# A change to a kernel

A Trainium2 kernel in Tile. Each change is traced through the code before it is run; then its result is given, and at the end why.

## The inputs

From the reference program:

~~~python
kernel_name = 'mk_seq_preln_d1_jaxref_r4_d8db09'
~~~

The reference program's inputs, by name, type and shape:

~~~text
L0_attn_x: float32 [8, 1024, 512]
L0_attn_W_to_kv: float32 [128, 512]
L0_attn_W_compress: float32 [64, 128]
L0_attn_ln_gamma: float32 [64]
L0_attn_ln_beta: float32 [64]
L0_attn_W_q_comp: float32 [64, 64]
L0_attn_W_kv_comp: float32 [128, 64]
L0_attn_W_comp2lat: float32 [128, 64]
L0_attn_W_out_res: float32 [512, 128]
L0_attn_b_out_res: float32 [512]
L0_ffn_W1: float32 [2048, 512]
L0_ffn_W2: float32 [512, 2048]
L0_ffn_W3: float32 [2048, 512]
~~~

## The kernel

This version passes the check below. Lines that stand in the diff are not repeated here, as marked.

~~~python
from contextlib import ExitStack
import numpy as np
import concourse.bass as bass
# ... lines 4 to 10 stand in the diff
AF = mybir.ActivationFunctionType
ALU = mybir.AluOpType
# ... lines 13 to 23 stand in the diff
    tc: tile.TileContext,
    x: bass.AP,
    wkv: bass.AP,
    wcT: bass.AP,
    wqkT: bass.AP,
    wv2: bass.AP,
    gam2: bass.AP,
    bet: bass.AP,
    wc2l: bass.AP,
    woutT: bass.AP,
    bout: bass.AP,
    w1t: bass.AP,
    w3t: bass.AP,
    w2t: bass.AP,
    cosd: bass.AP,
    sind: bass.AP,
    maskd: bass.AP,
    hadd: bass.AP,
    out: bass.AP,
):
# ... lines 44 to 310 stand in the diff
        OS = sp.tile([128, 512], F16, tag="QS", name=f"OS{g}", bufs=2)
# ... lines 312 to 427 stand in the diff
        0.133352146, 0.100000001, 0.0749894157, 0.0562341288, 0.0421696492, 0.0316227786,
        0.0237137359, 0.0177827943, 0.0133352149, 0.00999999978, 0.00749894232, 0.00562341325,
        0.00421696482, 0.00316227786, 0.00237137382, 0.00177827943, 0.00133352145, 0.00100000005,
        0.000749894185, 0.000562341302, 0.000421696488, 0.000316227786, 0.000237137385,
        0.00017782794, 0.00013335215], dtype=np.float32)
    fr = (inv[:, None] * np.arange(T, dtype=np.float32)[None, :]).astype(np.float32)
    fr = np.tile(fr.astype(np.float64), (4, 1))
    cos, sin = np.cos(fr).astype(np.float32), np.sin(fr).astype(np.float32)
    mask = np.where(np.arange(128)[None, :] > np.arange(128)[:, None],
                    np.float32(-1e37), np.float32(0)).astype(np.float32)
    h = np.ones((1, 1), np.float32)
    while h.shape[0] < 128:
        h = np.block([[h, h], [h, -h]])
    return cos, sin, mask, h.astype(np.float32)
def kernel(**inputs):
    import concourse.bacc as bacc
    from concourse.bass_utils import run_bass_kernel_spmd
    i = {k.replace("L0_", ""): np.asarray(v) for k, v in inputs.items()}
    wq, wkvc = i["attn_W_q_comp"], i["attn_W_kv_comp"]
    wk, wv = wkvc[0:64], wkvc[64:128]
    perm = np.r_[32:64, 0:32]
    plain = np.concatenate([wq, wk], 0).T
    rot = np.concatenate([wq[perm], wk[perm]], 0).T
    wqkT = np.stack([plain, rot], 1)
    gam = i["attn_ln_gamma"].reshape(64, 1)
    def blocks(w):
        return w.reshape(16, 128, 4, 128).transpose(0, 3, 2, 1).reshape(2048, 512)
    cos, sin, mask, had = _consts()
    arrs = {
        "x": i["attn_x"].reshape(8192, 512),
        "wkv": i["attn_W_to_kv"],
        "wcT": i["attn_W_compress"].T,
        "wqkT": np.concatenate([wqkT, wqkT], 0),
        "wv2": np.concatenate([wv, wv], 1),
        "gam2": np.concatenate([gam, gam], 0),
        "bet": i["attn_ln_beta"].reshape(64, 1),
        "wc2l": i["attn_W_comp2lat"],
        "woutT": i["attn_W_out_res"].T,
        "bout": i["attn_b_out_res"],
        "w1t": blocks(i["ffn_W1"]),
        "w3t": blocks(i["ffn_W3"]),
        "w2t": i["ffn_W2"].T,
        "cosd": cos,
        "sind": sin,
        "maskd": mask,
        "hadd": had,
    }
    arrs = {k: np.ascontiguousarray(v) for k, v in arrs.items()}
    nc = bacc.Bacc("TRN2", target_bir_lowering=False, num_devices=1, dynamic_dma_scratch_size=256)
    args = [nc.dram_tensor(k, v.shape, F32, kind="ExternalInput").ap() for k, v in arrs.items()]
    args.append(nc.dram_tensor("out", (8192, 512), F32, kind="ExternalOutput").ap())
    with tile.TileContext(nc) as tc:
        tile_latent_attn__then__fwht_ffn(tc, *args)
    r = run_bass_kernel_spmd(nc, [arrs], core_ids=[0])
    return r.results[0]["out"].reshape(8, 1024, 512)
~~~

## The check

Each version is built for the chip and then run in the instruction-level simulator with its race detector on. The run must end, and the outputs must be finite and agree with the reference within bounds. A version can fail by a data race, a semaphore race, a deadlock, NaN or inf, wrong values, a read of memory that it has not written, or a refusal by the build. The simulator fills memory that was never written with NaN and refuses most reads of bytes that still belong to an earlier tile. Tile gives a tile its slot at its first write; tiles of one tag take their slots in the order in which the code first writes them, while other ready work may be reordered; a deadlock over slots is found when the kernel is built. The race detector takes semaphore waits and drains, with what follows from them, as order. Queue order serves between TensorE's matmuls and transposes, except in the row-tile case below; on another engine it does not order a compute instruction's write after an earlier compute instruction's read, whatever the distance. It also counts as data races, when nothing orders them, two engines on one PSUM bank and 32-partition quadrant, reads included; two matmuls from different row tiles of one tiling mode into one bank and quadrant; and two Pool instructions in which different Q7 cores both read or both write the same 16 partitions, the cores being counted from each operand's start partition. A wait on an engine's compute instruction covers its earlier compute instructions. Most reads of SBUF or PSUM bytes last written under another tensor's name are refused, padding included.

## Change 1, to the kernel above

~~~diff
--- before.py
+++ after.py
@@ -4,7 +4,6 @@
 import concourse.tile as tile
 from concourse import bass_isa, mybir
 from concourse._compat import with_exitstack
-from concourse.masks import make_identity
 F16 = mybir.dt.float16
 F32 = mybir.dt.float32
 I32 = mybir.dt.int32
@@ -13,11 +12,17 @@
 AX = mybir.AxisListType
 T = 1024
 D = 512
-NG = 16
+NB = 8
+NCH = 2
+NP = 8
 EPS = 1e-5
-CW = 16.0
+CW = 64.0
 HK = 2.0 ** -22 / (CW * CW)
 NSC = 16.0
+PRODS = {
+    "P1": (0, 0), "P2": (1, 2), "P3": (6, 12), "P4": (2, 10),
+    "P5": (3, 4), "P6": (4, 6), "P7": (5, 8),
+}
 @with_exitstack
 def tile_latent_attn__then__fwht_ffn(
     ctx: ExitStack,
@@ -44,267 +49,314 @@
     nc = tc.nc
     V, S, G, PE = nc.vector, nc.scalar, nc.gpsimd, nc.tensor
     const = ctx.enter_context(tc.tile_pool(name="const", bufs=1))
-    wp = ctx.enter_context(tc.tile_pool(name="wp", bufs=1))
     sp = ctx.enter_context(tc.tile_pool(name="sp", bufs=1))
-    mm = ctx.enter_context(tc.tile_pool(name="mm", bufs=4, space=bass.MemoryType.PSUM))
-    at = ctx.enter_context(tc.tile_pool(name="at", bufs=4, space=bass.MemoryType.PSUM))
+    ps = ctx.enter_context(tc.tile_pool(name="ps", bufs=1, space=bass.MemoryType.PSUM))
+    dr = ctx.enter_context(tc.tile_pool(name="dr", bufs=1, space=bass.MemoryType.DRAM))
+    def bank(name, which="at", shape=(128, 512), dt=F32):
+        return ps.tile(list(shape), dt, tag=which, name=name, bufs={"mm": 5, "at": 3}[which])
     def ftile(name):
-        return sp.tile([128, 512], F32, tag="f", name=name, bufs=7)
+        return sp.tile([128, 512], F32, tag="f", name=name, bufs=6)
+    def gtile(name):
+        return sp.tile([128, 512], F32, tag="ft", name=name, bufs=10)
+    def tmp(shape, name, dt=F32):
+        return sp.tile(shape, dt, tag="hid", name=name, bufs=16)
     def stile(shape, name, dt=F32):
         return sp.tile(shape, dt, tag="s", name=name, bufs=24)
-    def load(shape, src, name, dt=F32, tmp=False):
-        t = sp.tile(shape, dt, tag="f", name=name, bufs=7) if tmp else const.tile(shape, dt, name=name)
+    def hilo(name):
+        return sp.tile([128, 2, 512], F16, tag="sp", name=name, bufs=4)
+    def load(shape, src, name, keep=False):
+        t = const.tile(shape, F32, name=name) if keep else tmp(shape, name)
         nc.sync.dma_start(t, src)
         return t
     xt = {}
-    def load_x(g):
-        for i in range(4):
-            r = g * 512 + i * 128
-            xt[g, i] = sp.tile([128, D], F32, tag="xy", name=f"x{g}_{i}", bufs=9)
-            nc.sync.dma_start(xt[g, i], x[r : r + 128, :])
-    load_x(0)
-    ident = const.tile([128, 128], F16, name="ident")
-    make_identity(nc, ident)
-    wkv_sb = load([128, D], wkv, "wkv_sb", tmp=True)
-    wcT_sb = load([128, 64], wcT, "wcT_sb", tmp=True)
-    wqkT_sb = load([128, 2, 128], wqkT, "wqkT_sb", tmp=True)
-    wv2_sb = load([64, 128], wv2, "wv2_sb", tmp=True)
+    def load_x(b, half):
+        for i in range(4 * half, 4 * half + 4):
+            r = b * T + i * 128
+            xt[b, i] = sp.tile([128, D], F32, tag="xy", name=f"x{b}_{i}", bufs=16)
+            nc.sync.dma_start(xt[b, i], x[r : r + 128, :])
+    load_x(0, 0)
+    wkv_sb = load([128, D], wkv, "wkv_sb")
+    wcT_sb = load([128, 64], wcT, "wcT_sb")
+    wqkT_sb = load([128, 2, 128], wqkT, "wqkT_sb")
+    wv2_sb = load([64, 128], wv2, "wv2_sb")
     gam_sb = load([128, 1], gam2, "gam_sb")
     bet_sb = load([64, 1], bet, "bet_sb")
-    wc2l_sb = load([128, 64], wc2l, "wc2l_sb", tmp=True)
-    cos_sb = load([128, T], cosd, "cos_sb")
-    sin_sb = load([128, T], sind, "sin_sb")
-    mask_sb = load([128, 128], maskd, "mask_sb")
-    had_sb = load([128, 128], hadd, "had_sb")
+    wc2l_sb = load([128, 64], wc2l, "wc2l_sb")
+    load_x(0, 1)
+    wo = load([128, D], woutT, "wo")
+    bo = load([128, D], bout.partition_broadcast(128), "bo")
+    cos_sb = load([128, T], cosd, "cos_sb", True)
+    sin_sb = load([128, T], sind, "sin_sb", True)
+    mask_sb = load([128, 128], maskd, "mask_sb", True)
+    had_sb = load([128, 128], hadd, "had_sb", True)
     nhalf = const.tile([128, 4], F32, name="nhalf")
     V.memset(nhalf, -0.5)
+    phalf = const.tile([128, 2], F32, name="phalf")
+    V.memset(phalf, 0.5)
     ones = const.tile([128, 1], F32, name="ones")
     V.memset(ones, 1.0)
-    def pow2_scale(mx, c, name, n=1):
+    def pow2_scale(mx, c, name, n=1, root=False):
         red = stile([128, n], f"{name}_red")
         G.partition_all_reduce(red, mx, 128, bass_isa.ReduceOp.max)
-        V.tensor_scalar(red, red, 2.0 ** -30, None, ALU.max)
+        V.tensor_scalar(red, red, 2.0 ** -60 if root else 2.0 ** -30, None, ALU.max)
+        if root:
+            G.tensor_tensor(red, red, phalf[:, 0:n], ALU.pow)
         e = stile([128, n], f"{name}_e")
         V.tensor_scalar(e.bitcast(I32), red.bitcast(I32), 0x7F800000, None, ALU.bitwise_and)
         s = stile([128, n], f"{name}_s")
         V.reciprocal(s, e)
-        if c != 1.0:
-            V.tensor_scalar(s, s, c, None, ALU.mult)
+        V.tensor_scalar(s, s, c, None, ALU.mult)
         return e, s
     def absmax(dst, src):
         V.tensor_reduce(dst, src, AX.X, ALU.max, apply_absolute_value=True)
-    psA = at.tile([128, 256], F32, tag="at", name="psA")
-    for k in range(4):
-        PE.matmul(psA[:, k * 64 : k * 64 + 64], wkv_sb[:, k * 128 : k * 128 + 128], wcT_sb,
-                  start=True, stop=True)
-    mA = stile([128, 1], "mA")
-    absmax(mA, psA)
-    _, sA = pow2_scale(mA, 2.0 ** 13, "sA")
-    aH = const.tile([128, 256], F16, name="aH")
-    aL = const.tile([128, 256], F16, name="aL")
-    S.activation(aH, psA, AF.Copy, scale=sA)
-    V.scalar_tensor_tensor(aL, psA, sA, aH, ALU.mult, ALU.subtract)
-    epc = const.tile([128, 1], F32, name="epc")
-    V.tensor_tensor(epc, sA, sA, ALU.mult)
-    V.tensor_scalar(epc, epc, EPS * 65536.0, None, ALU.mult)
-    wg = ftile("wg")
-    wgv = wg[:, 0:256].rearrange("p (a b) -> p a b", a=2)
-    V.tensor_scalar(wg[:, 0:256], wqkT_sb.rearrange("p a b -> p (a b)"), gam_sb, None, ALU.mult)
-    V.tensor_scalar(wgv[:, 1, 0:32], wgv[:, 1, 0:32], -1.0, None, ALU.mult)
-    V.tensor_scalar(wgv[:, 1, 64:96], wgv[:, 1, 64:96], -1.0, None, ALU.mult)
-    wab = ftile("wab")
-    V.tensor_scalar(wab[:, 0:128], wgv[:, 0, :], 0.0, None, ALU.max)
-    V.tensor_scalar(wab[:, 128:256], wgv[:, 0, :], 0.0, None, ALU.min)
-    V.tensor_tensor(wab[:, 0:128], wab[:, 0:128], wab[:, 128:256], ALU.subtract)
-    wrn = ftile("wrn")
-    wrv = wrn[:, 0:128]
-    V.tensor_copy(wrv, wqkT_sb[:, 1, :])
-    V.tensor_scalar(wrv[:, 0:32], wrv[:, 0:32], -1.0, None, ALU.mult)
-    V.tensor_scalar(wrv[:, 64:96], wrv[:, 64:96], -1.0, None, ALU.mult)
-    psB = at.tile([128, 4], F32, tag="at", name="psB")
-    PE.matmul(psB[:, 0:1], wqkT_sb[0:64, 0, :], bet_sb, start=True, stop=True)
-    PE.matmul(psB[:, 1:2], wrv[0:64, :], bet_sb, start=True, stop=True)
-    PE.matmul(psB[:, 2:3], wab[0:64, 0:128], ones[0:64], start=True, stop=True)
-    rb = stile([128, 4], "rb")
-    V.tensor_copy(rb[:, 0:3], psB[:, 0:3])
-    rbd = stile([128, 1], "rbd")
-    absmax(rbd, rb[:, 0:1])
-    V.scalar_tensor_tensor(rbd, rb[:, 2:3], 8.0, rbd, ALU.mult, ALU.add)
-    _, sQ = pow2_scale(rbd, 2.0 ** 13, "sQ")
-    qbias = const.tile([128, 2], F32, name="qbias")
-    V.tensor_scalar(qbias, rb[:, 0:2], sQ, None, ALU.mult)
-    kap = const.tile([128, 1], F32, name="kap")
-    V.reciprocal(kap, sQ)
-    V.tensor_tensor(kap, kap, kap, ALU.mult)
-    V.tensor_scalar(kap, kap, 0.125, None, ALU.mult)
-    wqs = ftile("wqs")
-    V.tensor_scalar(wqs[:, 0:256], wg[:, 0:256], sQ, 1.0 / NSC, ALU.mult, ALU.mult)
-    qwH = const.tile([128, 2, 128], F16, name="qwH")
-    qwL = const.tile([128, 2, 128], F16, name="qwL")
-    V.tensor_copy(qwH.rearrange("p a b -> p (a b)"), wqs[:, 0:256])
-    V.tensor_tensor(qwL.rearrange("p a b -> p (a b)"), wqs[:, 0:256],
-                    qwH.rearrange("p a b -> p (a b)"), ALU.subtract)
-    wo = ftile("wo")
-    nc.sync.dma_start(wo, woutT)
-    V.tensor_tensor(wo, wo, wkv_sb, ALU.add)
-    psY = at.tile([64, 512], F32, tag="at", name="psY")
-    PE.matmul(psY, wc2l_sb, wo, start=True, stop=True)
-    ysb = ftile("ysb")
-    S.copy(ysb[0:64, :], psY)
-    psM = at.tile([128, 512], F32, tag="at", name="psM")
-    PE.matmul(psM, wv2_sb, ysb[0:64, :], start=True, stop=True)
-    m0 = ftile("m0")
-    S.copy(m0[0:64, :], psM[0:64, :])
-    mg = ftile("mg")
-    V.tensor_scalar(mg, psM, gam_sb, None, ALU.mult)
-    mM = stile([128, 1], "mM")
-    absmax(mM, mg)
-    eM, sM = pow2_scale(mM, 2.0 ** 13, "sM")
-    moH = const.tile([128, 512], F16, name="moH")
-    moL = const.tile([128, 512], F16, name="moL")
-    S.activation(moH, mg, AF.Copy, scale=sM)
-    V.scalar_tensor_tensor(moL, mg, sM, moH, ALU.mult, ALU.subtract)
-    im4 = const.tile([128, 1], F32, name="im4")
-    V.tensor_scalar(im4, eM, 2.0 ** -15, None, ALU.mult)
-    betb = ftile("betb")
-    V.tensor_copy(betb[0:64, 0:128], bet_sb.broadcast_to([64, 128]))
-    psb = at.tile([128, 512], F32, tag="at", name="psb")
-    PE.matmul(psb, betb[0:64, 0:128], m0[0:64, :], start=True, stop=True)
-    bo = ftile("bo")
-    nc.sync.dma_start(bo, bout.partition_broadcast(128))
-    brow = const.tile([128, 512], F32, name="brow")
-    V.tensor_tensor(brow, psb, bo, ALU.add)
-    def ln_split_T(src, rs, mu, dst, nm):
-        z = ftile(f"z{nm}")
-        V.tensor_scalar(z, src, mu, rs, ALU.subtract, ALU.mult)
-        zs = sp.tile([128, 2, 512], F16, tag="sp", name=f"zs{nm}", bufs=2)
-        S.copy(zs[:, 0, :], z)
-        G.tensor_tensor(zs[:, 1, :], z, zs[:, 0, :], ALU.subtract)
-        pt = at.tile([128, 2, 4, 128], F16, tag="at", name=f"pt{nm}")
-        for hl in range(2):
-            for k in range(4):
-                PE.transpose(pt[:, hl, k, :], zs[:, hl, k * 128 : k * 128 + 128], ident)
-        V.tensor_copy(dst, pt)
+    def setup():
+        o = {}
+        psA = bank("psA", shape=(128, 256))
+        for k in range(4):
+            PE.matmul(psA[:, k * 64 : k * 64 + 64], wkv_sb[:, k * 128 : k * 128 + 128], wcT_sb,
+                      start=True, stop=True)
+        mA = stile([128, 1], "mA")
+        absmax(mA, psA)
+        _, sA = pow2_scale(mA, 2.0 ** 13, "sA")
+        o["aH"] = const.tile([128, 256], F16, name="aH")
+        o["aL"] = const.tile([128, 256], F16, name="aL")
+        S.activation(o["aH"], psA, AF.Copy, scale=sA)
+        V.scalar_tensor_tensor(o["aL"], psA, sA, o["aH"], ALU.mult, ALU.subtract)
+        epc = const.tile([128, 1], F32, name="epc")
+        V.tensor_tensor(epc, sA, sA, ALU.mult)
+        V.tensor_scalar(epc, epc, EPS * 65536.0, None, ALU.mult)
+        o["epc"] = epc
+        wg = tmp([128, 256], "wg")
+        wgv = wg.rearrange("p (a b) -> p a b", a=2)
+        wrv = tmp([128, 128], "wrv")
+        V.tensor_copy(wrv, wqkT_sb[:, 1, :])
+        for c in (0, 64):
+            V.tensor_scalar(wrv[:, c : c + 32], wrv[:, c : c + 32], -1.0, None, ALU.mult)
+        V.tensor_scalar(wgv[:, 0, :], wqkT_sb[:, 0, :], gam_sb, None, ALU.mult)
+        V.tensor_scalar(wgv[:, 1, :], wrv, gam_sb, None, ALU.mult)
+        wab = tmp([128, 256], "wab")
+        V.tensor_scalar(wab[:, 0:128], wgv[:, 0, :], 0.0, None, ALU.max)
+        V.tensor_scalar(wab[:, 128:256], wgv[:, 0, :], 0.0, None, ALU.min)
+        V.tensor_tensor(wab[:, 0:128], wab[:, 0:128], wab[:, 128:256], ALU.subtract)
+        psB = bank("psB", shape=(128, 4))
+        PE.matmul(psB[:, 0:1], wqkT_sb[0:64, 0, :], bet_sb, start=True, stop=True)
+        PE.matmul(psB[:, 1:2], wrv[0:64, :], bet_sb, start=True, stop=True)
+        PE.matmul(psB[:, 2:3], wab[0:64, 0:128], ones[0:64], start=True, stop=True)
+        rb = stile([128, 4], "rb")
+        V.tensor_copy(rb[:, 0:3], psB[:, 0:3])
+        rbd = stile([128, 1], "rbd")
+        absmax(rbd, rb[:, 0:1])
+        V.scalar_tensor_tensor(rbd, rb[:, 2:3], 8.0, rbd, ALU.mult, ALU.add)
+        _, sQ = pow2_scale(rbd, 2.0 ** 13, "sQ")
+        o["qbias"] = const.tile([128, 2], F32, name="qbias")
+        V.tensor_scalar(o["qbias"], rb[:, 0:2], sQ, None, ALU.mult)
+        kap = const.tile([128, 1], F32, name="kap")
+        V.reciprocal(kap, sQ)
+        V.tensor_tensor(kap, kap, kap, ALU.mult)
+        V.tensor_scalar(kap, kap, 0.125, None, ALU.mult)
+        o["kap"] = kap
+        wqs = tmp([128, 256], "wqs")
+        V.tensor_scalar(wqs, wg, sQ, 1.0 / NSC, ALU.mult, ALU.mult)
+        o["qwH"] = const.tile([128, 2, 128], F16, name="qwH")
+        o["qwL"] = const.tile([128, 2, 128], F16, name="qwL")
+        V.tensor_copy(o["qwH"].rearrange("p a b -> p (a b)"), wqs)
+        V.tensor_tensor(o["qwL"].rearrange("p a b -> p (a b)"), wqs,
+                        o["qwH"].rearrange("p a b -> p (a b)"), ALU.subtract)
+        V.tensor_tensor(wo, wo, wkv_sb, ALU.add)
+        psY = bank("psY", shape=(64, 512))
+        PE.matmul(psY, wc2l_sb, wo, start=True, stop=True)
+        ysb = tmp([64, 512], "ysb")
+        S.copy(ysb, psY)
+        psM = bank("psM")
+        PE.matmul(psM, wv2_sb, ysb, start=True, stop=True)
+        m0 = tmp([64, 512], "m0")
+        S.copy(m0, psM[0:64, :])
+        mg = tmp([128, 512], "mg")
+        V.tensor_scalar(mg, psM, gam_sb, None, ALU.mult)
+        mM = stile([128, 1], "mM")
+        absmax(mM, mg)
+        eM, sM = pow2_scale(mM, 2.0 ** 13, "sM")
+        o["moH"] = const.tile([128, 512], F16, name="moH")
+        o["moL"] = const.tile([128, 512], F16, name="moL")
+        S.activation(o["moH"], mg, AF.Copy, scale=sM)
+        V.scalar_tensor_tensor(o["moL"], mg, sM, o["moH"], ALU.mult, ALU.subtract)
+        o["im4"] = const.tile([128, 1], F32, name="im4")
+        V.tensor_scalar(o["im4"], eM, 2.0 ** -15, None, ALU.mult)
+        betb = tmp([64, 128], "betb")
+        V.tensor_copy(betb, bet_sb.broadcast_to([64, 128]))
+        psb = bank("psb")
+        PE.matmul(psb, betb, m0, start=True, stop=True)
+        o["brow"] = const.tile([128, 512], F32, name="brow")
+        V.tensor_tensor(o["brow"], psb, bo, ALU.add)
+        return o
     def ln_stats(tiles, nm):
         st = stile([128, 4, 6], f"st{nm}")
-        mv = stile([128, 4, 2], f"mv{nm}")
+        mv = const.tile([128, 4, 2], F32, tag=f"mv{nm[0]}", name=f"mv{nm}", bufs=3)
         for i, tl in enumerate(tiles):
             V.bn_stats(st[:, i, :], tl)
             V.bn_aggr(mv[:, i, :], st[:, i, :])
         v4 = stile([128, 4], f"v4{nm}")
         V.tensor_scalar(v4, mv[:, :, 1], EPS, 2.0 ** -16, ALU.add, ALU.mult)
-        rs = stile([128, 4], f"rs{nm}")
+        rs = const.tile([128, 4], F32, tag=f"rs{nm[0]}", name=f"rs{nm}", bufs=3)
         G.tensor_tensor(rs, v4, nhalf, ALU.pow)
         return mv, rs
-    KH, KL, N2, zT = {}, {}, {}, {}
-    def attention(g):
-        half = g % 2
-        if g + 1 < NG:
-            load_x(g + 1)
-        xs = [xt[g, i] for i in range(4)]
+    KH, KL, N2, LN2 = {}, {}, {}, {}
+    def attention(b, half, which="at"):
+        g = f"{b}_{half}"
+        xs = [xt[b, 4 * half + i] for i in range(4)]
         mv, rs = ln_stats(xs, f"a{g}")
-        pc = at.tile([128, 4, 64], F32, tag="at", name=f"pc{g}")
-        for i in range(4):
-            z1 = sp.tile([128, 2, 4, 128], F16, tag="tp", name=f"z1{g}_{i}", bufs=3)
-            ln_split_T(xs[i], rs[:, i : i + 1], mv[:, i, 0:1], z1, f"a{g}_{i}")
-            G.tensor_tensor(xs[i], xs[i], brow, ALU.add)
+        yield
+        pc = None
+        z1s = {}
+        def tpt(name):
+            if which == "mm":
+                return tmp([128, 2, 4, 128], name, F16)
+            return sp.tile([128, 2, 4, 128], F16, tag="tp", name=name, bufs=3)
+        def cproj(i):
             n = 0
             for k in range(4):
-                for zz, ww in ((0, aH), (1, aH), (0, aL)):
-                    PE.matmul(pc[:, i, :], z1[:, zz, k, :], ww[:, k * 64 : k * 64 + 64],
+                for zz, ww in ((0, c["aH"]), (1, c["aH"]), (0, c["aL"])):
+                    PE.matmul(pc[:, i, :], z1s[i][:, zz, k, :], ww[:, k * 64 : k * 64 + 64],
                               start=(n == 0), stop=(n == 11))
                     n += 1
+        for i in range(6):
+            if i == 2:
+                pc = bank(f"pc{g}", which, (128, 4, 64))
+            if i >= 2:
+                cproj(i - 2)
+            if i < 4:
+                z = ftile(f"z{g}_{i}")
+                V.tensor_scalar(z, xs[i], mv[:, i, 0:1], rs[:, i : i + 1], ALU.subtract, ALU.mult)
+                zs = hilo(f"zs{g}_{i}")
+                S.copy(zs[:, 0, :], z)
+                G.tensor_tensor(zs[:, 1, :], z, zs[:, 0, :], ALU.subtract)
+                G.tensor_tensor(xs[i], xs[i], c["brow"], ALU.add)
+                z1s[i] = tpt(f"z1{g}_{i}")
+                nc.sync.dma_start_transpose(z1s[i].rearrange("p a b c -> p (a b) c"),
+                                            zs.rearrange("p a b -> p (a b)"))
+            yield
         st = stile([128, 4, 6], f"stc{g}")
         mc = stile([128, 4, 2], f"mvc{g}")
         for i in range(4):
             V.bn_stats(st[:, i, :], pc[:, i, :])
             V.bn_aggr(mc[:, i, :], st[:, i, :])
         vc = stile([128, 4], f"vc{g}")
-        V.tensor_scalar(vc, mc[:, :, 1], epc, NSC ** -2, ALU.add, ALU.mult)
+        V.tensor_scalar(vc, mc[:, :, 1], c["epc"], NSC ** -2, ALU.add, ALU.mult)
         rc = stile([128, 4], f"rc{g}")
         G.tensor_tensor(rc, vc, nhalf, ALU.pow)
-        nT = sp.tile([128, 512], F16, tag="nT", name=f"nT{g}", bufs=1)
-        pn = at.tile([128, 512], F16, tag="at", name=f"pn{g}")
+        yield
+        nT = sp.tile([128, 4, 128], F16, tag="nT", name=f"nT{g}", bufs=1)
+        n2 = sp.tile([128, 4, 128], F16, tag="n2", name=f"n2{g}", bufs=3)
         for i in range(4):
             nf = sp.tile([128, 64], F32, tag="nf", name=f"nf{g}_{i}", bufs=3)
             V.tensor_scalar(nf, pc[:, i, :], mc[:, i, 0:1], rc[:, i : i + 1], ALU.subtract, ALU.mult)
-            n2 = sp.tile([128, 128], F16, tag="n2", name=f"n2{g}_{i}", bufs=12)
-            V.tensor_copy(n2[:, 0:64], nf)
-            V.tensor_tensor(n2[:, 64:128], nf, n2[:, 0:64], ALU.subtract)
-            N2[half * 4 + i] = n2
-            PE.transpose(pn[:, i * 128 : i * 128 + 128], n2, ident)
-        S.copy(nT, pn)
+            V.tensor_copy(n2[:, i, 0:64], nf)
+            V.tensor_tensor(n2[:, i, 64:128], nf, n2[:, i, 0:64], ALU.subtract)
+        N2[half] = n2
+        nc.sync.dma_start_transpose(nT, n2.rearrange("p a b -> p (a b)"))
+        yield
+        yield
+        pqs = []
+        for r in range(2):
+            pq = bank(f"pq{g}_{r}", which)
+            rhs = nT.rearrange("p a b -> p (a b)")
+            PE.matmul(pq, c["qwH"][:, r, :], rhs, start=True, stop=False)
+            PE.matmul(pq, c["qwL"][:, r, :], rhs, start=False, stop=True)
+            pqs.append(pq)
         qk = []
         for r, tab in ((0, cos_sb), (1, sin_sb)):
-            pq = at.tile([128, 512], F32, tag="at", name=f"pq{g}_{r}")
-            PE.matmul(pq, qwH[:, r, :], nT, start=True, stop=False)
-            PE.matmul(pq, qwL[:, r, :], nT, start=False, stop=True)
             q = ftile(f"q{g}_{r}")
-            V.scalar_tensor_tensor(q, pq, qbias[:, r : r + 1], tab[:, half * 512 : half * 512 + 512],
-                                   ALU.add, ALU.mult)
+            V.scalar_tensor_tensor(q, pqs[r], c["qbias"][:, r : r + 1],
+                                   tab[:, half * 512 : half * 512 + 512], ALU.add, ALU.mult)
             qk.append(q)
+        yield
         G.tensor_tensor(qk[0], qk[0], qk[1], ALU.add)
         q = qk[0]
         QS = sp.tile([128, 512], F16, tag="QS", name=f"QS{g}", bufs=2)
-        kh = sp.tile([128, 512], F16, tag="K", name=f"kh{g}", bufs=6)
-        kl = sp.tile([128, 512], F16, tag="K", name=f"kl{g}", bufs=6)
+        kh = sp.tile([128, 512], F16, tag="K", name=f"kh{g}", bufs=5)
+        kl = sp.tile([128, 512], F16, tag="K", name=f"kl{g}", bufs=5)
         KH[half], KL[half] = kh, kl
+        S.copy(kh[64:128, :], q[64:128, :])
         S.copy(QS[0:64, :], q[0:64, :])
-        S.copy(kh[64:128, :], q[64:128, :])
+        V.tensor_tensor(kl[64:128, :], q[64:128, :], kh[64:128, :], ALU.subtract)
         V.tensor_tensor(QS[64:128, :], q[0:64, :], QS[0:64, :], ALU.subtract)
-        V.tensor_tensor(kl[64:128, :], q[64:128, :], kh[64:128, :], ALU.subtract)
         V.tensor_copy(kh[0:64, :], kh[64:128, :])
         V.tensor_copy(kl[0:64, :], kl[64:128, :])
-        po = at.tile([128, 512], F32, tag="at", name=f"po{g}")
+        yield
         ssum = stile([128, 4, 2], f"ss{g}")
-        for i in range(4):
+        po = None
+        live = {}
+        def scores(i):
             qi = QS[:, i * 128 : i * 128 + 128]
             chunks = [(0, 4), (1, i + 1)] if half else [(0, i + 1)]
             nm = stile([128, 2], f"nm{g}_{i}")
             pss = []
             for ci, (kk, nb) in enumerate(chunks):
                 w = nb * 128
-                ps = at.tile([128, 512], F32, tag="at", name=f"ps{g}_{i}_{ci}")
-                PE.matmul(ps[:, 0:w], qi, KH[kk][:, 0:w], start=True, stop=False)
-                PE.matmul(ps[:, 0:w], qi, KL[kk][:, 0:w], start=False, stop=True)
+                p = bank(f"ps{g}_{i}_{ci}", which)
+                PE.matmul(p[:, 0:w], qi, KH[kk][:, 0:w], start=True, stop=False)
+                PE.matmul(p[:, 0:w], qi, KL[kk][:, 0:w], start=False, stop=True)
                 if ci == len(chunks) - 1:
-                    V.tensor_tensor(ps[:, w - 128 : w], ps[:, w - 128 : w], mask_sb, ALU.add)
-                V.tensor_reduce(nm[:, ci : ci + 1], ps[:, 0:w], AX.X, ALU.max, negate=True)
-                pss.append(ps)
+                    V.tensor_tensor(p[:, w - 128 : w], p[:, w - 128 : w], mask_sb, ALU.add)
+                V.tensor_reduce(nm[:, ci : ci + 1], p[:, 0:w], AX.X, ALU.max, negate=True)
+                pss.append(p)
             bm = stile([128, 1], f"bm{g}_{i}")
             if len(chunks) == 2:
-                V.scalar_tensor_tensor(bm, nm[:, 0:1], nm[:, 1:2], kap, ALU.min, ALU.mult)
+                V.scalar_tensor_tensor(bm, nm[:, 0:1], nm[:, 1:2], c["kap"], ALU.min, ALU.mult)
             else:
-                V.tensor_tensor(bm, nm[:, 0:1], kap, ALU.mult)
-            nblk = sum(c[1] for c in chunks)
-            j = 0
+                V.tensor_tensor(bm, nm[:, 0:1], c["kap"], ALU.mult)
+            pf = []
             for ci, (kk, nb) in enumerate(chunks):
                 w = nb * 128
                 p = ftile(f"p{g}_{i}_{ci}")
-                S.activation(p[:, 0:w], pss[ci][:, 0:w], AF.Exp, bias=bm, scale=kap,
+                S.activation(p[:, 0:w], pss[ci][:, 0:w], AF.Exp, bias=bm, scale=c["kap"],
                              accum_out=ssum[:, i, ci : ci + 1])
-                ph = sp.tile([128, 2, 512], F16, tag="sp", name=f"ph{g}_{i}_{ci}", bufs=2)
+                pf.append((kk, nb, p))
+            live[i] = pf
+        def probs(i):
+            res = []
+            for ci, (kk, nb, p) in enumerate(live[i]):
+                w = nb * 128
+                ph = hilo(f"ph{g}_{i}_{ci}")
                 V.tensor_scalar(ph[:, 0, 0:w], p[:, 0:w], 4096.0, None, ALU.mult)
                 V.scalar_tensor_tensor(ph[:, 1, 0:w], p[:, 0:w], 4096.0, ph[:, 0, 0:w],
                                        ALU.mult, ALU.subtract)
-                pp = at.tile([128, 4, 2, 128], F16, tag="at", name=f"pp{g}_{i}_{ci}")
-                for b in range(nb):
+                pT = tpt(f"pT{g}_{i}_{ci}")
+                if nb == 4:
+                    nc.sync.dma_start_transpose(pT.rearrange("p a b c -> p (a b) c"),
+                                                ph.rearrange("p a b -> p (a b)"))
+                else:
                     for hl in range(2):
-                        PE.transpose(pp[:, b, hl, :], ph[:, hl, b * 128 : b * 128 + 128], ident)
-                pT = sp.tile([128, 4, 2, 128], F16, tag="tp", name=f"pT{g}_{i}_{ci}", bufs=3)
-                S.copy(pT[:, 0:nb], pp[:, 0:nb])
-                for b in range(nb):
+                        nc.sync.dma_start_transpose(pT[:, hl, 0:nb], ph[:, hl, 0:w])
+                res.append((kk, nb, pT))
+            live[i] = res
+        def av(i):
+            nblk = sum(e[1] for e in live[i])
+            j = 0
+            for kk, nb, pT in live[i]:
+                for bk in range(nb):
                     for hl in range(2):
-                        PE.matmul(po[:, i * 128 : i * 128 + 128], N2[kk * 4 + b], pT[:, b, hl, :],
+                        PE.matmul(po[:, i * 128 : i * 128 + 128], N2[kk][:, bk, :], pT[:, hl, bk, :],
                                   start=(j == 0), stop=(j == 2 * nblk - 1))
                         j += 1
+        for i in range(4):
+            scores(i)
+            yield
+            if i >= 1:
+                if i == 1:
+                    po = bank(f"po{g}", which)
+                av(i - 1)
+            probs(i)
+            yield
+        yield
+        av(3)
         rsc = stile([128, 4], f"rsc{g}")
         if half:
             V.tensor_tensor(rsc, ssum[:, :, 0], ssum[:, :, 1], ALU.add)
             V.reciprocal(rsc, rsc)
         else:
             V.reciprocal(rsc, ssum[:, :, 0])
-        V.tensor_scalar(rsc, rsc, im4, None, ALU.mult)
+        V.tensor_scalar(rsc, rsc, c["im4"], None, ALU.mult)
         ot = ftile(f"ot{g}")
         S.copy(ot[0:64, :], po[64:128, :])
         V.tensor_tensor(ot[0:64, :], ot[0:64, :], po[0:64, :], ALU.add)
@@ -312,116 +364,345 @@
         S.activation(OS[0:64, :], ot[0:64, :], AF.Copy, scale=2.0 ** -14)
         V.scalar_tensor_tensor(OS[64:128, :], ot[0:64, :], 2.0 ** -14, OS[0:64, :],
                                ALU.mult, ALU.subtract)
+        yield
         for i in range(4):
-            pf = at.tile([128, 512], F32, tag="at", name=f"pf{g}_{i}")
-            PE.matmul(pf, OS[:, i * 128 : i * 128 + 128], moH, start=True, stop=False)
-            PE.matmul(pf, OS[:, i * 128 : i * 128 + 128], moL, start=False, stop=True)
+            pf = bank(f"pf{g}_{i}", which)
+            PE.matmul(pf, OS[:, i * 128 : i * 128 + 128], c["moH"], start=True, stop=False)
+            PE.matmul(pf, OS[:, i * 128 : i * 128 + 128], c["moL"], start=False, stop=True)
             V.scalar_tensor_tensor(xs[i], pf, rsc[:, i : i + 1], xs[i], ALU.mult, ALU.add)
-        mv, rs = ln_stats(xs, f"f{g}")
-        zt = sp.tile([128, 2, 4, 512], F16, tag="zT", name=f"zT{g}", bufs=2)
+            if i % 2:
+                yield
+        LN2[b, half] = ln_stats(xs, f"f{g}")
+        yield
+    zc = {}
+    def zcgen(b):
+        zc[b] = sp.tile([128, 2, 14, 512], F16, tag="zc", name=f"zc{b}", bufs=1)
         for i in range(4):
-            ln_split_T(xs[i], rs[:, i : i + 1], mv[:, i, 0:1],
-                       zt[:, :, :, i * 128 : i * 128 + 128], f"f{g}_{i}")
-        zT[g] = zt
-    w13, a1, iv, w2, hid = {}, {}, {}, {}, {}
-    def prep13(h):
-        ms = stile([128, 2], f"ms{h}")
-        raw = []
-        for m, wt in enumerate((w1t, w3t)):
-            r = ftile(f"wr{h}_{m}")
+            za, zb = ftile(f"za{b}_{i}"), ftile(f"zb{b}_{i}")
+            for half, z in ((0, za), (1, zb)):
+                mv, rs = LN2[b, half]
+                V.tensor_scalar(z, xt[b, 4 * half + i], mv[:, i, 0:1], rs[:, i : i + 1],
+                                ALU.subtract, ALU.mult)
+            ta, tb = ftile(f"ta{b}_{i}"), ftile(f"tb{b}_{i}")
+            lo_, hi_ = slice(0, 256), slice(256, 512)
+            V.tensor_tensor(ta[:, lo_], zb[:, lo_], za[:, lo_], ALU.subtract)
+            G.tensor_tensor(tb[:, lo_], zb[:, hi_], zb[:, lo_], ALU.subtract)
+            V.tensor_tensor(ta[:, hi_], zb[:, hi_], ta[:, lo_], ALU.subtract)
+            V.tensor_tensor(tb[:, hi_], za[:, hi_], ta[:, hi_], ALU.subtract)
+            yield
+            for n, (src, kb, nk) in enumerate(((za, 0, 4), (ta, 4, 4), (tb, 8, 4), (zb, 12, 2))):
+                h = hilo(f"zs{b}_{i}_{n}")
+                w = nk * 128
+                sv = src[:, 512 - w : 512]
+                S.copy(h[:, 0, 0:w], sv)
+                (G if n % 2 else V).tensor_tensor(h[:, 1, 0:w], sv, h[:, 0, 0:w], ALU.subtract)
+                for hl in range(2):
+                    nc.sync.dma_start_transpose(
+                        zc[b][:, hl, kb : kb + nk, i * 128 : i * 128 + 128], h[:, hl, 0:w])
+                if n == 1:
+                    yield
+            yield
+    wd = {(p, m): dr.tile([128, 3584], F16, name=f"wd{p}_{m}") for p in range(NP) for m in range(2)}
+    wsb = {}
+    gs = {}
+    def wtile(b, p, m):
+        wsb[b, p, m] = sp.tile([128, 2, 7, 2, 128], F16, tag="w13", name=f"w{b}_{p}_{m}", bufs=3)
+        return wsb[b, p, m]
+    def load_w(b, p, m):
+        w = wtile(b, p, m)
+        nc.sync.dma_start(w.rearrange("p a b c d -> p (a b c d)"), wd[p, m])
+    def wscale():
+        ss = const.tile([128, 2, 16], F32, name="wss")
+        for h in range(16):
+            for m, wt in enumerate((w1t, w3t)):
+                r = gtile(f"wn{h}_{m}")
+                nc.sync.dma_start(r, wt[h * 128 : h * 128 + 128, :])
+                S.activation(r, r, AF.Square, accum_out=ss[:, m, h : h + 1])
+                if m:
+                    yield
+        mx = stile([128, 2], "wmx")
+        for m in range(2):
+            V.tensor_reduce(mx[:, m : m + 1], ss[:, m, :], AX.X, ALU.max)
+        e, s = pow2_scale(mx, CW, "ws", 2, root=True)
+        gs["s"] = const.tile([128, 2], F32, name="gs_s")
+        V.tensor_copy(gs["s"], s)
+        gs["a1"] = const.tile([128, 1], F32, name="gs_a1")
+        V.tensor_scalar(gs["a1"], e[:, 0:1], 1.0 / (512.0 * CW), None, ALU.mult)
+        gs["iv"] = const.tile([128, 1], F32, name="gs_iv")
+        V.tensor_scalar(gs["iv"], e[:, 0:1], e[:, 1:2], 32.0, ALU.mult, ALU.mult)
+        yield
+    def prep13(p, m):
+        wt = (w1t, w3t)[m]
+        alloc = gtile if p == 0 else ftile
+        r0, r1 = alloc(f"wr{p}_{m}_0"), alloc(f"wr{p}_{m}_1")
+        for j, r in enumerate((r0, r1)):
+            h = 2 * p + j
             nc.sync.dma_start(r, wt[h * 128 : h * 128 + 128, :])
-            absmax(ms[:, m : m + 1], r)
-            raw.append(r)
-        e, s = pow2_scale(ms, CW, f"w{h}", 2)
-        for m in range(2):
-            wt = wp.tile([128, 2, 4, 128], F16, name=f"w{h}_{m}")
-            hi, lo = (wt[:, j].rearrange("p a b -> p (a b)") for j in range(2))
-            S.activation(hi, raw[m], AF.Copy, scale=s[:, m : m + 1])
-            V.scalar_tensor_tensor(lo, raw[m], s[:, m : m + 1], hi, ALU.mult, ALU.subtract)
-            w13[h, m] = wt
-        a1[h] = const.tile([128, 1], F32, name=f"a1_{h}")
-        V.tensor_scalar(a1[h], e[:, 0:1], 1.0 / (512.0 * CW), None, ALU.mult)
-        iv[h] = const.tile([128, 1], F32, name=f"iv_{h}")
-        V.tensor_scalar(iv[h], e[:, 0:1], e[:, 1:2], 32.0, ALU.mult, ALU.mult)
-    def ffn1(g, h):
-        ps = []
-        for m in range(2):
-            p = mm.tile([128, 512], F32, tag="mm", name=f"gu{g}_{h}_{m}", bufs=4)
-            n = 0
-            for k in range(4):
-                for a, b in ((0, 0), (0, 1), (1, 0)):
-                    PE.matmul(p, w13[h, m][:, a, k, :], zT[g][:, b, k, :],
-                              start=(n == 0), stop=(n == 11))
-                    n += 1
-            ps.append(p)
-        t = ftile(f"t{g}_{h}")
-        S.activation(t, ps[0], AF.Tanh, scale=a1[h])
-        V.scalar_tensor_tensor(t, t, 1.0, ps[0], ALU.add, ALU.mult)
-        V.scalar_tensor_tensor(t, ps[1], HK, t, ALU.mult, ALU.mult)
-        hd = sp.tile([128, 2, 512], F16, tag="hid", name=f"hid{g}_{h}", bufs=17)
-        S.copy(hd[:, 0, :], t)
-        G.tensor_tensor(hd[:, 1, :], t, hd[:, 0, :], ALU.subtract)
-        hid[g, h] = hd
+        yield
+        yield
+        sa = alloc(f"wsa{p}_{m}")
+        w = wtile(0, p, m)
+        hi, lo = (w[:, j].rearrange("p a b c -> p (a b c)") for j in range(2))
+        s = gs["s"][:, m : m + 1]
+        def split(src, o, n):
+            S.activation(hi[:, o : o + n], src, AF.Copy, scale=s)
+            V.scalar_tensor_tensor(lo[:, o : o + n], src, s, hi[:, o : o + n], ALU.mult, ALU.subtract)
+        G.tensor_tensor(sa[:, 0:256], r1[:, 0:256], r1[:, 256:512], ALU.add)
+        split(r0, 0, 512)
+        yield
+        G.tensor_tensor(sa[:, 256:512], sa[:, 0:256], r0[:, 0:256], ALU.subtract)
+        split(r1[:, 256:512], 512, 256)
+        yield
+        G.tensor_tensor(r1[:, 0:256], r0[:, 0:256], r1[:, 0:256], ALU.subtract)
+        V.tensor_tensor(r1[:, 256:512], r0[:, 256:512], sa[:, 256:512], ALU.subtract)
+        split(sa, 768, 512)
+        yield
+        split(r1, 1280, 512)
+        nc.sync.dma_start(wd[p, m], w.rearrange("p a b c d -> p (a b c d)"))
+        yield
+    w2 = {}
     iw2 = const.tile([128, 1], F32, name="iw2")
     def prep2():
         cur = {}
         for h in range(16):
-            r = ftile(f"w2r{h}")
+            r = gtile(f"w2r{h}")
             nc.sync.dma_start(r, w2t[h * 128 : h * 128 + 128, :])
-            p = mm.tile([128, 512], F32, tag="mm", name=f"hd{h}", bufs=4)
+            p = bank(f"hd{h}", "mm")
             PE.matmul(p, had_sb, r, start=True, stop=True)
-            cur[h] = wp.tile([128, 512], F32, tag="w2", name=f"w2a{h}", bufs=18)
+            cur[h] = sp.tile([128, 512], F32, tag="w2", name=f"w2a{h}", bufs=17)
             S.copy(cur[h], p)
+            yield
         for lv in range(4):
             d = 1 << lv
-            nxt = {}
+            n = 0
             for h in range(16):
                 if h & d:
                     continue
-                for o, op in ((h, ALU.add), (h + d, ALU.subtract)):
-                    nxt[o] = wp.tile([128, 512], F32, tag="w2", name=f"w2b{lv}_{o}", bufs=18)
-                    e = V if (h ^ (h >> 1) ^ (o >> lv)) & 1 else G
-                    e.tensor_tensor(nxt[o], cur[h], cur[h + d], op)
-            cur = nxt
-        mw = stile([128, 16], "mw")
+                t = gtile(f"w2b{lv}_{h}")
+                e = V if n % 3 == 2 else G
+                n += 1
+                e.tensor_tensor(t, cur[h], cur[h + d], ALU.add)
+                e.tensor_tensor(cur[h + d], cur[h], cur[h + d], ALU.subtract)
+                S.copy(cur[h], t)
+                yield
+        mw = const.tile([128, 16], F32, name="mw")
         for h in range(16):
-            V.tensor_scalar(cur[h], cur[h], iv[h], None, ALU.mult)
             absmax(mw[:, h : h + 1], cur[h])
+            if h % 4 == 3:
+                yield
         m1 = stile([128, 1], "m1")
         V.tensor_reduce(m1, mw, AX.X, ALU.max)
-        e, s = pow2_scale(m1, 2.0 ** 13, "sw2")
-        V.tensor_scalar(iw2, e, 2.0 ** -13 / float(np.sqrt(2048.0)), None, ALU.mult)
+        e, s0 = pow2_scale(m1, 2.0 ** 13, "sw2")
+        V.tensor_scalar(iw2, e, gs["iv"], 2.0 ** -13 / float(np.sqrt(2048.0)), ALU.mult, ALU.mult)
+        s = const.tile([128, 1], F32, name="sw2k")
+        V.tensor_copy(s, s0)
+        yield
         for h in range(16):
-            w2[h] = wp.tile([128, 2, 512], F16, tag="w2", name=f"w2f{h}", bufs=18)
+            w2[h] = sp.tile([128, 2, 512], F16, tag="w2", name=f"w2f{h}", bufs=17)
             S.activation(w2[h][:, 0, :], cur[h], AF.Copy, scale=s)
             V.scalar_tensor_tensor(w2[h][:, 1, :], cur[h], s, w2[h][:, 0, :], ALU.mult, ALU.subtract)
-    def ffn2(g):
-        for i in range(4):
-            p = mm.tile([128, 512], F32, tag="mm", name=f"o{g}_{i}", bufs=4)
-            n = 0
-            for h in range(16):
-                for a, b in ((0, 0), (0, 1), (1, 0)):
-                    PE.matmul(p, hid[g, h][:, a, i * 128 : i * 128 + 128], w2[h][:, b, :],
-                              start=(n == 0), stop=(n == 47))
+            if h % 2:
+                yield
+    hid = {}
+    tg = {}
+    later = []
+    def tick():
+        for e in list(later):
+            e[0] -= 1
+        for e in list(later):
+            if e[0] <= 0:
+                later.remove(e)
+                e[1]()
+    def prod(u, nm, bk, start):
+        wi, kb = PRODS[nm]
+        w, z = wsb[u["b"], u["p"], u["m"]], zc[u["b"]]
+        n = 0
+        for k in range(2):
+            for a, q in ((0, 0), (0, 1), (1, 0)):
+                PE.matmul(bk, w[:, a, wi, k, :], z[:, q, kb + k, :],
+                          start=(start and n == 0), stop=(n == 5), skip_group_check=True)
+                n += 1
+    def consume(u, ab, src):
+        b, p = u["b"], u["p"]
+        nm = f"{b}_{p}_{ab}"
+        if u["m"] == 0:
+            t = gtile(f"t{nm}")
+            S.activation(t, src, AF.Tanh, scale=gs["a1"])
+            V.scalar_tensor_tensor(t, t, 1.0, src, ALU.add, ALU.mult)
+            tg[ab, p] = t
+        else:
+            t = tg.pop((ab, p))
+            V.scalar_tensor_tensor(t, src, HK, t, ALU.mult, ALU.mult)
+            hd = sp.tile([128, 2, 512], F16, tag="hid", name=f"hid{nm}", bufs=16)
+            S.copy(hd[:, 0, :], t)
+            G.tensor_tensor(hd[:, 1, :], t, hd[:, 0, :], ALU.subtract)
+            hid[b, p, ab] = hd
+    def p4(u):
+        prod(u, "P4", u["X"], False)
+        later.append([1, lambda: consume(u, "21", u["X"])])
+    def p3(u):
+        prod(u, "P3", u["Z"], False)
+        V.tensor_tensor(u["s2"], u["s2"], u["Z"], ALU.add)
+        later.append([1, lambda: consume(u, "12", u["s2"])])
+    def run_unit(u, prev):
+        nm = f"{u['b']}_{u['p']}_{u['m']}"
+        u["X"] = bank(f"X{nm}", "mm")
+        prod(u, "P1", u["X"], True)
+        s1 = gtile(f"s1{nm}")
+        S.copy(s1, u["X"])
+        yield
+        Y = bank(f"Y{nm}", "mm")
+        prod(u, "P2", Y, True)
+        V.tensor_tensor(s1, s1, Y, ALU.add)
+        later.append([2, lambda: consume(u, "11", s1)])
+        yield
+        if prev:
+            p4(prev)
+            yield
+        prod(u, "P6", u["X"], False)
+        u["s2"] = gtile(f"s2{nm}")
+        S.copy(u["s2"], u["X"])
+        yield
+        u["Z"] = bank(f"Z{nm}", "mm")
+        prod(u, "P5", u["Z"], True)
+        yield
+        if prev:
+            p3(prev)
+            yield
+        prod(u, "P7", u["X"], False)
+        s3 = gtile(f"s3{nm}")
+        S.copy(s3, u["X"])
+        V.tensor_tensor(s3, s3, u["Z"], ALU.add)
+        later.append([2, lambda: consume(u, "22", s3)])
+        yield
+    acc = {}
+    def f2_part(b, i, pairs, first, last):
+        if first:
+            acc[i] = bank(f"o{b}_{i}_{pairs[0]}", "mm")
+        hf = i // 4
+        c0 = (i % 4) * 128
+        n, tot = 0, 6 * len(pairs)
+        for p in pairs:
+            for hb in range(2):
+                h = hid[b, p, "%d%d" % (hb + 1, hf + 1)]
+                for a, q in ((0, 0), (0, 1), (1, 0)):
+                    PE.matmul(acc[i], h[:, a, c0 : c0 + 128], w2[2 * p + hb][:, q, :],
+                              start=(first and n == 0), stop=(last and n == tot - 1))
                     n += 1
-            y = xt[g, i]
-            V.scalar_tensor_tensor(y, p, iw2, y, ALU.mult, ALU.add)
-            r = g * 512 + i * 128
+    def f2_done(b, i, final):
+        y = xt[b, i]
+        V.scalar_tensor_tensor(y, acc[i], iw2, y, ALU.mult, ALU.add)
+        if final:
+            r = b * T + i * 128
             nc.sync.dma_start(out[r : r + 128, :], y)
-    attention(0)
-    for g in range(NG):
-        if g == 0:
-            for h in range(16):
-                prep13(h)
-                ffn1(0, h)
-            prep2()
-            attention(1)
-        else:
-            if g + 1 < NG:
-                attention(g + 1)
-            for h in range(16):
-                ffn1(g, h)
-        ffn2(g)
+    def f2(b, ch, u):
+        pr = list(range(ch * NP // NCH, (ch + 1) * NP // NCH))
+        final = ch == NCH - 1
+        f2_part(b, 0, pr[:2], True, False)
+        yield
+        p4(u)
+        yield
+        f2_part(b, 0, pr[2:-1], False, False)
+        yield
+        p3(u)
+        yield
+        for i in (1, 2):
+            f2_part(b, i, pr[:2], True, False)
+            yield
+            f2_part(b, i, pr[2:-1], False, False)
+            yield
+        for i in range(3):
+            f2_part(b, i, pr[-1:], False, True)
+            f2_done(b, i, final)
+            yield
+        for i in range(3, 8):
+            f2_part(b, i, pr[:2], True, False)
+            yield
+            f2_part(b, i, pr[2:], False, True)
+            f2_done(b, i, final)
+            yield
+    def drain(it):
+        if it is not None:
+            for _ in it:
+                pass
+    def chain(*its):
+        for it in its:
+            yield from it
+    def att_next(b):
+        load_x(b, 0)
+        yield
+        yield
+        yield from attention(b, 0)
+        load_x(b, 1)
+        yield
+        yield
+        yield from attention(b, 1)
+    with tc.manual_schedule():
+        c = setup()
+        a0, a1 = attention(0, 0, "mm"), attention(0, 1, "at")
+        wsc = wscale()
+        w2p = prep2()
+        next(a0)
+        next(a0)
+        more = True
+        while more:
+            more = False
+            for it in (a0, a1, wsc, w2p, w2p):
+                if next(it, 0) is None:
+                    more = more or it in (a0, a1, wsc)
+        drain(wsc)
+        units = [(b, ch, p, m) for b in range(NB) for ch in range(NCH)
+                 for p in range(ch * NP // NCH, (ch + 1) * NP // NCH) for m in range(2)]
+        preps = {0: prep13(0, 0)}
+        z = zcgen(0)
+        more = True
+        while more:
+            more = False
+            for it in (z, preps[0], w2p):
+                if next(it, 0) is None:
+                    more = more or it is not w2p
+        drain(preps[0])
+        prev = None
+        side = None
+        n = 0
+        for q, (b, ch, p, m) in enumerate(units):
+            first = p % (NP // NCH) == 0 and m == 0
+            lastu = (p + 1) % (NP // NCH) == 0 and m == 1
+            if first and ch == (1 if b == 0 else 0):
+                drain(side)
+                side = att_next(b + 1) if b + 1 < NB else None
+            pre = None
+            if q + 1 < len(units) and units[q + 1][0] == 0:
+                pre = prep13(*units[q + 1][2:4])
+            u = {"b": b, "p": p, "m": m}
+            for _ in run_unit(u, prev):
+                tick()
+                n += 1
+                if pre is not None:
+                    next(pre, None)
+                if b == 0 and ch == 0:
+                    next(w2p, None)
+                    next(w2p, None)
+                if side is not None and (b == 0 or n % 2):
+                    next(side, None)
+            drain(pre)
+            if q + 2 < len(units) and units[q + 2][0] > 0:
+                nb, _, np_, nm_ = units[q + 2]
+                load_w(nb, np_, nm_)
+            prev = u
+            if lastu:
+                if b == 0 and ch == 0:
+                    drain(w2p)
+                if ch == NCH - 1:
+                    drain(side)
+                    side = zcgen(b + 1) if b + 1 < NB else None
+                for _ in f2(b, ch, u):
+                    tick()
+                    if side is not None:
+                        next(side, None)
+                while later:
+                    tick()
+                prev = None
 def _consts():
     inv = np.array([
         1.0, 0.749894202, 0.562341332, 0.421696514, 0.316227764, 0.237137362, 0.177827939,
~~~

### Trace

1. Hunks in order.
- Imports: `make_identity` goes; `CW` becomes 64; `PRODS` lists seven block products.
- Pools: PSUM tags `mm` 5, `at` 3; DRAM pool `dr`; SBUF tags `f` 6, `ft` 10, `hid` 16 (shared with `tmp`), `sp` 4, `xy` 16.
- `pow2_scale` gains `root`; `setup()` moves its temporaries to `hid`.
- `attention` becomes a generator; PE transposes become `nc.sync.dma_start_transpose`; `n2` 3, `K` 5.
- `zcgen` (`zc` 1), `wscale`, `prep13` (`w13` 3, `wd`), in-place `prep2` (`w2` 17), `run_unit`, `f2`, and a driver under `tc.manual_schedule()`.

2. Does SBUF hold it? Bytes per partition in `sp`: f 12288, ft 20480, hid 32768, s 24×96 = 2304, sp 8192, xy 32768, tp 6144, nT 1024, n2 3072, nf 768, QS 2048, K 5120, zc 28672, w13 3×7168 = 21504, w2 34816: 211968. `const`: large tiles 15360, twelve small tiles at 32, `wss` 128, `mw` 64, twelve `mv`/`rs` slots at 32: 16320. Total 228288. The Trainium skill, "SBUF — State Buffer", gives 224 KiB = 229376, about 208 KiB with a 16 KiB scratch. That disagrees with the passing code, which sums the same way to 228896; `dynamic_dma_scratch_size=256` resolves it, leaving about 229,000. Margin about 700 bytes. PSUM: 5+3 = 8 banks.

3. Is the block algebra right? A11, A12 are the halves of `r0`, A21, A22 of `r1`. `split` offsets 0, 512, 768, 1280 give indices 0 A11, 1 A12, 2 A22, 3 S1 = A21+A22, 4 S2 = S1−A11, 5 S3 = A11−A21, 6 S4 = A12−S2; 1792 columns, all written. `r1[:, 256:512]` is overwritten only after its `split`. `zc` blocks: 0 B11, 2 B21, 4 T1 = B12−B11, 6 T2 = B22−T1, 8 T3 = B22−B12, 10 B21−T2, 12 B22. Then `s1` = P1+P2 = C11; `s2` = P1+P6; `s3` = P1+P6+P7+P5 = C22; `p4` adds A22(B21−T2) to X, giving C21; `p3` gives `s2`+P5+P3 = C12. `f2_part` reads key "(hb+1)(hf+1)" with `w2[2 * p + hb]`, matching row block and token half.

4. Do continued accumulations survive? The Trainium skill, "PSUM — Partial Sum Buffer", says a first matmul clears written-bits only in its own bank, the last flag has no effect, and a synchronised mid-group read is allowed. X, Y, Z and each `acc[i]` own a bank, so P6, P7, P4 add onto X and P3 onto Z. In `pc` and `po` each column group ends before the next `start`. In `consume` the VectorE read of X needs `t` from the ScalarE read, so the two engines are ordered.

5. Scales: G = g·256·CW/e1, so G·`a1` = g/2. The hidden value is silu·u·2^-5/(e1·e3), and `iv` = 32·e1·e3, now folded into `iw2`, undoes it. Scaled weights stay below 128, S4 below 512, and `z` at 256 times a normalised value stays under 5800, T terms under 23200: inside fp16. `gs["iv"]` is set in round 17; `prep2` reads it at step 53, round 27 at the earliest.

6. PSUM slots. `at`, half 1: `scores(1)` takes two banks, freed by the Exp; `po` plus two score banks make 3. `mm`: previous X and Z, X, Y make 4; `p4(prev)` is consumed at the next tick, before Z. In `f2`, X and Z are consumed before `acc[1]` and `acc[2]` open. Peak at or under 5.

7. SBUF slots. `hid`: 9 loads plus 8 temporaries make 17, but `wkv_sb` and `wcT_sb` are finished before `betb`. Each chunk makes 4×4 = 16 hidden tiles, freed by `f2` before the next chunk. `nT` (1): `a0` runs two steps ahead, so its `pq` matmuls are written just before the `nT` transpose of `a1`. `tp`: `av(i - 1)` precedes `probs(i)`, two live. `w13`: after unit 14, tiles 14, 15 and the load for 16 make 3; during preparation q−1, q, q+1 make 3. `w2`: 16 plus one, each `cur[h]` freed in turn. `xy`: batches b and b+1. `f`: 3 for `prep13` plus 2 for attention. `ft` peaks near 8. No tag overflows.

8. Can `zc` (`bufs=1`) deadlock? In `f2(0, 1, u)`: step 1 runs the arithmetic of `zcgen(1)`; step 2 runs `p4(u)`, then the first transpose into `zc[1]`; step 4 runs `p3(u)`, which still reads `zc[0]`. So the transpose is written before the last read of the old tile, and it holds the SP queue until that read ends. What does `p3` need? Its weights were loaded after unit q−2, Z was read in `run_unit`, and the TensorE work ahead of it, `f2_part(b, 0, pr[2:-1], ...)`, reads hidden tiles made earlier. The four `hilo` tiles of i = 0 fit `sp` 4, so ScalarE and VectorE do not stall before step 4. Nothing on that path sits behind the held transfer; no cycle forms. The same holds for b = 1 to 6, and b = 7 has no side. How `manual_schedule` treats such a hold is not in the printed lines.

9. Transposes. The Trainium skill, "DMA: Bandwidth & Descriptors", asks for HWDGE, an SBUF destination, a 2-byte type, partitions in multiples of 16, 32-byte alignment and one stream at a time. All come from `nc.sync`, in F16, on 128 partitions, at offsets in multiples of 256 bytes. With `nb < 4`, `ph[:, hl, 0:w]` and `pT[:, hl, 0:nb]` are written and `av` reads `bk < nb`. For n = 3, `h[:, hl, 0:256]` is written and read. The four i cover all 512 columns of all 14 blocks.

10. Remaining accesses. `wd[p, m]` is stored in batch 0 and first loaded after unit 14; it is a pool tile, so the order is tracked. Pool operands are SBUF from partition 0. The reordered `QS` and `kl` subtractions have both inputs on the same start partition. The removed PE transposes carried no hand-written waits. `KH[0]` and `N2[0]` are set by `a0` before `a1` uses them.

11. No fault is certain. The possible ones, in order: a build deadlock on `zc`, a refusal over the margin of about 700 bytes or the strided transpose destination, a layout difference in the three-dimensional transpose. The riskiest access is the transpose into `zc[b + 1]` ahead of `p3(u)`; it closes because `prod(u, "P3", u["Z"], False)` depends on nothing queued behind it. The version is expected to pass.

Verdict before the run: it passes the check (chance of passing: 58 in 100).

### Result

The version passed the check.

## Why change 1 passed

A near version deadlocked:

~~~text
DeadlockException: Deadlock detected!
Tile t0_1_11_1681 (needed by I-1682, InstActivation from kernel.py::532) is waiting for a slot of tag 'ft' of pool 'sp' (bufs=9); all of that tag's slots are held by s10_1_0_1632, s20_0_1_1560, t0_0_12_1588, t0_0_21_1548, wr1_1_0_1497, wr1_1_1_1499, wr2_0_0_1621, wr2_0_1_1623, wsa1_1_1638.
If the tiles on a line above must be live at the same time, raise bufs= for their tag or give some of them another tag.
  line 770, in kernel: with tile.TileContext(nc) as tc:
~~~

From that version to this one (the hunks that bear on the fault; 3 others are left out):

~~~diff
--- before.py
+++ after.py
@@ -58,5 +58,5 @@
         return sp.tile([128, 512], F32, tag="f", name=name, bufs=6)
     def gtile(name):
-        return sp.tile([128, 512], F32, tag="ft", name=name, bufs=9)
+        return sp.tile([128, 512], F32, tag="ft", name=name, bufs=10)
     def tmp(shape, name, dt=F32):
         return sp.tile(shape, dt, tag="hid", name=name, bufs=16)
@@ -434,14 +434,12 @@
     def prep13(p, m):
         wt = (w1t, w3t)[m]
-        raw = []
-        for j in range(2):
-            r = gtile(f"wr{p}_{m}_{j}")
+        alloc = gtile if p == 0 else ftile
+        r0, r1 = alloc(f"wr{p}_{m}_0"), alloc(f"wr{p}_{m}_1")
+        for j, r in enumerate((r0, r1)):
             h = 2 * p + j
             nc.sync.dma_start(r, wt[h * 128 : h * 128 + 128, :])
-            raw.append(r)
-        yield
-        a11, a12 = raw[0][:, 0:256], raw[0][:, 256:512]
-        a21, a22 = raw[1][:, 0:256], raw[1][:, 256:512]
-        sa, sb = gtile(f"wsa{p}_{m}"), gtile(f"wsb{p}_{m}")
+        yield
+        yield
+        sa = alloc(f"wsa{p}_{m}")
         w = wtile(0, p, m)
         hi, lo = (w[:, j].rearrange("p a b c -> p (a b c)") for j in range(2))
@@ -671,21 +669,10 @@
             first = p % (NP // NCH) == 0 and m == 0
             lastu = (p + 1) % (NP // NCH) == 0 and m == 1
-            if first and ch == 0:
+            if first and ch == (1 if b == 0 else 0):
                 drain(side)
                 side = att_next(b + 1) if b + 1 < NB else None
-            if b == 0:
-                pre = preps.get(q + 1)
-                if q + 2 < len(units):
-                    nb, _, np_, nm_ = units[q + 2]
-                    if nb == 0:
-                        preps[q + 2] = prep13(np_, nm_)
-                        next(preps[q + 2])
-                    else:
-                        load_w(nb, np_, nm_)
-            else:
-                pre = None
-                if q + 2 < len(units):
-                    nb, _, np_, nm_ = units[q + 2]
-                    load_w(nb, np_, nm_)
+            pre = None
+            if q + 1 < len(units) and units[q + 1][0] == 0:
+                pre = prep13(*units[q + 1][2:4])
             u = {"b": b, "p": p, "m": m}
             for _ in run_unit(u, prev):
~~~

The near version failed on the slot count of tag `ft`. The rule comes from the message: tiles of one tag that must be live together cannot outnumber `bufs`.

In the near version, `consume` asks for `t0_1_11` while all nine slots are held. Four holders come from `run_unit` and `consume`: `s10_1_0`, `s20_0_1`, `t0_0_12`, `t0_0_21`. Five come from `prep13`: `wr1_1_0`, `wr1_1_1`, `wsa1_1`, `wr2_0_0`, `wr2_0_1`. The last two are there because `next(preps[q + 2])` started the loads two units ahead. A tenth slot was needed. `s10_1_0` is the input of the waiting activation, and the code writes the last readers of the other eight later. The build found the deadlock, so no program existed.

Three changes relieve the tag at that point, and the run does not separate them: `bufs=10`, the end of the prefetch two units ahead, and `alloc = gtile if p == 0 else ftile`, which alone removes all five preparation holders. From p = 1 on, the preparation tiles sit in `f`, and `pre = prep13(*units[q + 1][2:4])` keeps one preparation open at a time. At the same point `ft` holds 4 + 1 = 5 tiles of `bufs=10`; its peak in code order is 6. At its peak, in the second chunk of batch 0, `f` holds three preparation tiles and two of attention, 5 of 6. `bufs=10` alone, with the old `prep13`, is not run.

On a chip. No chip run of this version is shown, and a pass in the simulator leaves that open.

The trace in hindsight. The forecast was right. Step 7 decided it, but it gave the tag that deadlocked the near version one uncounted clause, and step 11 ranked `zc` riskiest instead. Step 7 is false in "`ft` peaks near 8": the peak is 6 (`t` for 22, 21, 12, `s2`, `s3` and the next `s1`); `prep2` finishes its `gtile` steps, 48 of them, within the first loop's 52. The byte sums of step 2 recount correctly. Step 8 is false for the case it traces in "Its weights were loaded after unit q−2": in batch 0 `prep13` writes them during unit q−1, and `load_w` serves only later batches; either way they precede the held transfer. Step 8 rested on unprinted behaviour of `manual_schedule`, step 9 on the unprinted layout of the three-dimensional transpose. The pass settles, for the build and simulator, the `zc` hold, the margin of about 700 bytes and the strided transpose destination.

To carry over. When generators are interleaved by hand and share a pool tag, list by name the tiles live at each step, prefetched and deferred ones included, and compare the peak with `bufs`.
